# A change to a kernel

A Trainium2 kernel in raw Bass. Each change is traced through the code before it is run; then its result is given, and at the end why.

## The inputs

From the reference program:

~~~python
kernel_name = 'mk_xattn_ffn_d2_seqx_r8_96eee0'
~~~

The reference program's inputs, by name, type and shape:

~~~text
x: float32 [8, 256, 128]
ctx_1024: float32 [8, 256, 128]
itok_BxS_8_8191: int32 [8, 256]
itok_BxS2_1_8191: int32 [8, 256]
mask_BxSxS2_if1: int32 [8, 256, 256]
L0_xattn_wq_w: float32 [128, 128]
L0_xattn_wq_b: float32 [128]
L0_xattn_wk_w: float32 [128, 128]
L0_xattn_wk_b: float32 [128]
L0_xattn_wv_w: float32 [128, 128]
L0_xattn_wv_b: float32 [128]
L0_xattn_wo_w: float32 [128, 128]
L0_xattn_wo_b: float32 [128]
L0_ffn_Wg: float32 [128, 8]
L0_ffn_bg: float32 [8]
L0_ffn_W1: float32 [8, 128, 512]
L0_ffn_b1: float32 [8, 512]
L0_ffn_W2: float32 [8, 512, 128]
L0_ffn_b2: float32 [8, 128]
L1_xattn_W_q: float32 [128, 128]
L1_xattn_W_k: float32 [128, 128]
L1_xattn_W_v: float32 [128, 128]
L1_xattn_W_o: float32 [128, 128]
L1_ffn_W_fc: float32 [512, 128]
L1_ffn_W_proj: float32 [128, 512]
~~~

## The kernel

This version passes the check below. Parts that the changes do not touch are left out, as marked.

~~~python
from contextlib import ExitStack
import numpy as np
import concourse.bass as bass
from concourse import mybir
F32 = mybir.dt.float32
F16 = mybir.dt.float16
BF16 = mybir.dt.bfloat16
I32 = mybir.dt.int32
U32 = mybir.dt.uint32
ALU = mybir.AluOpType
ACT = mybir.ActivationFunctionType
AX = mybir.AxisListType
P = 128
B, S, D, H = 8, 256, 128, 16
DH = D // H
QT = S // P
NT = B * QT
HG = 4
NG = H // HG
NE, HID = 8, 512
HC = HID // P
EPS = 1e-5
STEPS, BETA = 5, 0.9
# ... lines 24 to 30 left out
M0, MROWS = 96, 3 * HG
PB0 = M0 + MROWS
K_ROWS = PB0 + 3
PARTS = 3
MASKED = -1e30
def constants():
    eye = np.eye(P, dtype=np.float32)
    before = np.triu(np.ones((P, P), np.float32), 1)
# ... lines 39 to 59 left out
    ly = {n: sem(f"L{index}_{n}") for n in names}
    ly.update(index=index, bias=index == 0, position=index == 1)
# ... lines 62 to 68 left out
def build(nc, t, out):
    with ExitStack() as ctx:
        def sb(name, shape, dt=F32):
            return ctx.enter_context(nc.sbuf_tensor(name, shape, dt))
# ... lines 73 to 76 left out
        X = sb("X", [P, NT + QT, D])
        eye = sb("eye", [P, P])
        eye16 = sb("eye16", [P, P], F16)
        head_mask = sb("head_mask", [P, HG])
        W = {}
        for L in range(2):
            for n in "qkvo":
                W[n, L] = sb(f"w{n}{L}", [P, D])
        qkb = sb("qkb", [P, 2])
        qkbs = sb("qkbs", [P, 2])
        vb = sb("vb", [P, D])
        ob = sb("ob", [P, D])
        ctxT = [sb(f"ctxT{i}", [P, S]) for i in range(2)]
        xn = [sb(f"xn{i}", [P, QT, D]) for i in range(2)]
# ... lines 91 to 98 left out
        q_hi = [sb(f"q_hi{i}", [P, S], F16) for i in range(2)]
        q_lo = [sb(f"q_lo{i}", [P, S], F16) for i in range(2)]
        k_hi, k_lo = sb("k_hi", [P, S], F16), sb("k_lo", [P, S], F16)
        k_rep = sb("k_rep", [P, NG, S], F16)
        Qt = [sb(f"Qt{i}", [P, NG, S], F16) for i in range(2)]
        Kt = [sb(f"Kt{i}", [P, H, S], F16) for i in range(2)]
# ... lines 105 to 108 left out
        mparts = [sb(f"mparts{i}", [P, QT, H, PARTS], F16) for i in range(2)]
        Pt = [sb(f"Pt{i}", [P, HG, QT * S]) for i in range(NG)]
        Osb = [sb(f"Osb{i}", [P, NG, S]) for i in range(2)]
        rc = sb("rc", [P, QT, H])
        rsum = sb("rsum", [P, QT, H])
        attn = sb("attn", [P, QT, D])
        aT = sb("aT", [P, S])
        S1 = [psum(f"S1_{i}", [P, QT, S]) for i in range(2)]
        S2 = [psum(f"S2_{i}", [P, 2, QT, S]) for i in range(2)]
        M = [psum(f"M{i}", [P, 512]) for i in range(2)]
        M16 = [m[:, :].bitcast(F16) for m in M]
        O_BANK = (1, 0, 1, 1)
# ... lines 121 to 124 left out
        pos_parts = sb("pos_parts", [P, PARTS, S], F16)
        mask_bias = sb("mask_bias", [P, NT, S], BF16)
        eye_bf = sb("eye_bf", [P, P], BF16)
        mask_min = sb("mask_min", [P, 1])
        mask_hit = sb("mask_hit", [P, 1])
        mask_any = sb("mask_any", [P, 1], I32)
        mk = {n: sem(f"mask_{n}") for n in ("raw", "own", "count", "any")}
        ly = [layer(0, sem), layer(1, sem)]
# ... lines 133 to 139 stand in the diff
        wraw = [sb(f"wraw{i}", [P, W_CHUNK, P]) for i in range(2)]
        braw = sb("braw", [P, 40])
        brest = sb("brest", [P, 40])
        bparts = sb("bparts", [P, PARTS, 40], F16)
        b1rows = sb("b1rows", [P, NE * HID], F16)
        b2rows = sb("b2rows", [P, NE * D], F16)
        ones16 = sb("ones16", [P, P], F16)
        wg = sb("wg", [P, NE])
        bg = sb("bg", [P, NE])
        xn2 = Pt[2][:, :, :].rearrange("p i (t d) -> p (i t) d", d=D)
        before = sb("before", [P, P])
# ... lines 151 to 173 left out
        zero = sb("zero", [P, D])
        xs_dram = nc.dram_tensor("sorted_x", (SLOT_TILES * P, D), F32).ap()
        ys_dram = nc.dram_tensor("sorted_y", (SLOT_TILES * P, D), F32).ap()
        gT = [sb(f"gT{i}", [P, S]) for i in range(2)]
# ... lines 178 to 181 left out
        xt = [sb(f"xt{i}", [P, D]) for i in range(2)]
        x_hl = [sb(f"x_hl{i}", [P, 2, P], F16) for i in range(2)]
        hs = [sb(f"hs{i}", [P, HID]) for i in range(2)]
        hf = [sb(f"hf{i}", [P, HID]) for i in range(2)]
        h_hi = [sb(f"h_hi{i}", [P, HID], F16) for i in range(2)]
        h_lo = [sb(f"h_lo{i}", [P, HID], F16) for i in range(2)]
        ysb = [sb(f"ysb{i}", [P, D]) for i in range(2)]
        yg = Pt[3][:, :, :].rearrange("p i (t d) -> p (i t) d", d=D)
        moe = {n: sem(f"moe_{n}") for n in (
# ... lines 191 to 208 stand in the diff
                slot_fn(s, s % 2, s)
            with eng.Fori(1, 3) as i:
                for par in range(2):
                    slot_fn(2 * i + par, par, None)
            for s in (6, 7, 8):
                slot_fn(s, s % 2, s)
        def exists(s, d):
            return s is None or 0 <= s + d < B
        def attention_on_tensor(pe, ly, masked):
            def p1(b, par, h):
# ... lines 219 to 224 left out
                if not (isinstance(b, int) and b == 0 and h < 2):
                    pe.wait_ge(ly["max_done"], 16 * b + h - 1)
                for q in range(QT):
                    mm = pe.matmul(S1[h % 2][:, q, :], Qt[par][0:K_ROWS, h // HG, q * P:(q + 1) * P],
                                   Kt[par][0:K_ROWS, h, :], start=True, stop=not masked)
                    if masked:
                        mm = pe.matmul(S1[h % 2][:, q, :], eye_bf[:, :], mask_bias[:, bass.ds(b * QT + q, 1), :]
                                       .rearrange("p t n -> p (t n)"), start=False, stop=True)
                mm.then_inc(ly["p1_done"], 1)
            def p2(b, par, pair):
                if pair % 4 == 0:
                    pe.wait_ge(ly["mT_copied"], 2 * b + pair // 4 + 1)
                if not (isinstance(b, int) and b == 0 and pair < 2):
                    pe.wait_ge(ly["exp_done"], 8 * b + pair - 1)
                for hh in range(2):
                    h = 2 * pair + hh
                    for k in range(QT):
                        mm = pe.matmul(S2[pair % 2][:, hh, k, :], Kt[par][0:K_ROWS, h, k * P:(k + 1) * P],
                                       Qt[par][0:K_ROWS, h // HG, :], start=True, stop=not masked)
                        for q in range(QT if masked else 0):
                            mm = pe.matmul(S2[pair % 2][:, hh, k, q * P:(q + 1) * P],
                                           mask_bias[:, bass.ds(b * QT + q, 1), k * P:(k + 1) * P]
                                           .rearrange("p t n -> p (t n)"), eye_bf[:, :],
                                           start=False, stop=q == QT - 1)
                mm.then_inc(ly["p2_done"], 1)
            def pv(b, par, g):
# ... lines 251 to 253 left out
                for k in range(QT):
                    for i in range(HG):
                        mm = pe.matmul(M[O_BANK[g]][32 * i:32 * i + 32, 0:S], Vt[par][:, k, HG * g + i, :],
                                       Pt[g][:, i, k * S:(k + 1) * S], start=(k == 0), stop=(k == QT - 1))
                mm.then_inc(ly["pv_done"], 1)
            def m_turn(b, par, half, bank):
                pe.wait_ge(ly["m_parts"], 2 * b + half + 1)
                for g in range(2):
                    for q in range(QT):
                        h = 8 * half + HG * g
                        mm = pe.transpose(M16[bank][0:MROWS, g * S + q * P:g * S + (q + 1) * P],
                                          mparts[par][:, q, h:h + HG, :].rearrange("p h c -> p (h c)"), eye16[:, :])
                mm.then_inc(ly["mT_done"], 1)
            def slot_fn(b, par, s):
                new, nxt, cur, old, older = (exists(s, d) for d in (2, 1, 0, -1, -2))
# ... lines 269 to 276 left out
                if new:
# ... lines 278 to 286 left out
                    for q in range(QT):
                        mm = pe.transpose(M[0][:, q * P:(q + 1) * P], xn[par][:, q, :], eye[:, :])
                    mm.then_inc(ly["xnT_done"], 1)
# ... lines 290 to 311 left out
                if nxt:
# ... lines 313 to 316 left out
                    for k in range(QT):
                        mm = pe.matmul(M[0][:, k * D:(k + 1) * D], ctxT[par1][:, k * P:(k + 1) * P],
                                       W["v", ly["index"]][:, :], start=True, stop=True)
                    mm.then_inc(ly["v_done"], 1)
                def o_turn(q):
                    for g in range(NG):
                        mm = pe.transpose(M[1][:, g * P:(g + 1) * P], Osb[par1][:, g, q * P:(q + 1) * P], eye[:, :])
                    mm.then_inc(ly["ot_done"], 1)
# ... lines 325 to 341 left out
                if old:
                    pe.wait_ge(ly["ot_norm"], 2 * b)
                    for q in range(QT):
                        mm = pe.transpose(M[1][:, q * P:(q + 1) * P], attn[:, q, :], eye[:, :])
                    mm.then_inc(ly["aT_done"], 1)
                pair(6)
                if old:
# ... lines 349 to 353 left out
                    for q in range(QT):
                        mm = pe.matmul(M[0][:, q * D:(q + 1) * D], aT[:, q * P:(q + 1) * P], W["o", ly["index"]][:, :],
                                       start=True, stop=True)
                    mm.then_inc(ly["op_done"], 1)
# ... lines 358 to 365 left out
        def attention_on_scalar(act, ly):
            def o_copy(b, par, g):
                act.wait_ge(ly["pv_done"], 4 * b + g + 1)
                act.activation(Osb[par][:, g, :], M[O_BANK[g]][:, 0:S], ACT.Copy).then_inc(ly["o_copied"], 1)
            def slot_fn(b, par, s):
                new, nxt, cur, old, older = (exists(s, d) for d in (2, 1, 0, -1, -2))
# ... lines 372 to 380 left out
                def m_copy(bb, pp, half, bank):
                    act.wait_ge(ly["mT_done"], 2 * bb + half + 1)
                    act.activation(Qt[pp][M0:M0 + MROWS, 2 * half:2 * half + 2, :].rearrange("p g n -> p (g n)"),
                                   M16[bank][0:MROWS, 0:2 * S], ACT.Copy).then_inc(ly["mT_copied"], 1)
                exp(0)
                if new:
# ... lines 387 to 389 left out
                    act.activation(xnT[:, :], M[0][:, 0:S], ACT.Copy).then_inc(ly["xnT_copied"], 1)
# ... lines 391 to 393 left out
                if new:
# ... lines 395 to 402 left out
                    act.activation(q_hi[par][:, :], qf[:, :], ACT.Copy).then_inc(ly["q_hi"], 1)
# ... lines 404 to 406 left out
                if new:
# ... lines 408 to 415 left out
                    act.activation(k_hi[:, :], kf[:, :], ACT.Copy).then_inc(ly["k_hi"], 1)
# ... lines 417 to 422 left out
                if nxt:
                    m_copy(b + 1, 1 - par, 0, 0)
                    if ly["bias"]:
                        act.wait_ge(moe[f"wraw{1 - par}"], 8 * (b + par) + 16)
                        raw = wraw[1 - par][:, :, :].rearrange("p k n -> p (k n)")
                        act.activation(raw, raw, ACT.Copy, scale=WS).then_inc(moe["scaled"], 1)
# ... lines 429 to 435 left out
                if old:
# ... lines 437 to 439 left out
                    act.activation(aT[:, :], M[1][:, 0:S], ACT.Copy).then_inc(ly["aT_copied"], 1)
# ... lines 441 to 447 left out
        def norm_stats(v, b, own, var):
            for q in range(QT):
                i = v.bn_stats(st6[:, q, :], X[:, b * QT + q, :])
            i.then_inc(own, 1)
            v.wait_ge(own, 2 * b + 1)
# ... lines 453 to 455 left out
            i.then_inc(own, 1)
            v.wait_ge(own, 2 * b + 2)
            v.tensor_scalar(ve[:, :], mv[:, :, 1], EPS, None, ALU.add).then_inc(var, 1)
# ... lines 459 to 467 left out
        def attention_on_vector(v, ly):
            def reduce(b, par, h):
                v.wait_ge(ly["p1_done"], 16 * b + h + 1)
                v.tensor_reduce(nm[par][:, :, h], S1[h % 2][:, :, :], AX.X, ALU.max, negate=True)\
                 .then_inc(ly["max_done"], 1)
            def parts(b, par, half):
                hs = slice(8 * half, 8 * half + 8)
                base = 6 * b + 3 * half
                v.wait_ge(ly["max_done"], 16 * b + 8 * half + 8)
                if not (isinstance(b, int) and b < 2):
                    v.wait_ge(ly["mT_done"], 2 * b - 3 + half)
                v.tensor_scalar(mparts[par][:, :, hs, 0], nm[par][:, :, hs], 1.0 / MROW, None, ALU.mult)\
                 .then_inc(ly["own"], 1)
                v.wait_ge(ly["own"], base + 1)
                v.scalar_tensor_tensor(mr[:, :, :], nm[par][:, :, hs], 1.0 / MROW, mparts[par][:, :, hs, 0],
                                       ALU.mult, ALU.subtract).then_inc(ly["own"], 1)
                v.wait_ge(ly["own"], base + 2)
                v.tensor_copy(mparts[par][:, :, hs, 1], mr[:, :, :]).then_inc(ly["own"], 1)
                v.wait_ge(ly["own"], base + 3)
                v.tensor_tensor(mparts[par][:, :, hs, 2], mr[:, :, :], mparts[par][:, :, hs, 1],
                                ALU.subtract).then_inc(ly["m_parts"], 1)
            def zero_m(b, par, half):
                if not (isinstance(b, int) and b < 2):
                    v.wait_ge(ly["p2_done"], 8 * (b - 2) + 4 * half + 4)
                v.memset(Qt[par][M0:M0 + MROWS, 2 * half:2 * half + 2, :], 0.0).then_inc(ly["m_zeroed"], 1)
            def o_norm(b, q):
                ot = M[1][:, :].rearrange("p (h r) -> p h r", r=32)
                v.wait_ge(ly["ot_done"], 2 * b + q + 1)
                if ly["position"]:
                    v.tensor_scalar(rsum[:, q, :], ot[:, :, DH], 1.0, None, ALU.add).then_inc(ly["ot_sum"], 1)
# ... lines 498 to 502 left out
                if q == 0 and not (isinstance(b, int) and b == 0):
                    v.wait_ge(ly["aT_done"], b)
                v.tensor_tensor(attn[:, q, :].rearrange("p (h d) -> p h d", d=DH), ot[:, :, 0:DH],
                                rc[:, q, :].unsqueeze(2).to_broadcast([P, H, DH]), ALU.mult).then_inc(ly["ot_norm"], 1)
            def slot_fn(b, par, s):
                nxt, cur, old = (exists(s, d) for d in (1, 0, -1))
                ahead = s is None or s <= 5
                def r(i):
                    if nxt:
                        reduce(b + 1, 1 - par, 2 * i)
                        reduce(b + 1, 1 - par, 2 * i + 1)
                r(0)
                if nxt:
# ... lines 516 to 521 stand in the diff
                if old and ly["bias"]:
                    for q in range(QT):
                        i = v.tensor_tensor(X[:, (b - 1) * QT + q, :], X[:, (b - 1) * QT + q, :], ob[:, :], ALU.add)
                    i.then_inc(ly["x_biased"], 1)
                r(2)
                if ahead:
                    if nxt:
                        v.wait_ge(ly["xnT_done"], b + 2)
                    norm_apply(v, b + 3, xn[1 - par], ly["xrstd"], ly["xn_ready"])
                r(3)
                if nxt:
                    parts(b + 1, 1 - par, 0)
                    v.wait_ge(ly["v_done"], b + 2)
                    if old:
                        v.wait_ge(ly["pv_done"], 4 * b)
                    src = M[0][:, 0:S].rearrange("p (k h d) -> p k h d", k=QT, h=H)
                    dst = Vt[1 - par]
                    if ly["bias"]:
                        for k in range(QT):
                            i = v.tensor_tensor(dst[:, k, :, 0:DH], src[:, k], vb[:, :].rearrange("p (h d) -> p h d", d=DH),
                                                ALU.add)
# ... lines 543 to 546 left out
                if exists(s, 2):
                    zero_m(b + 2, par, 0)
                if old:
                    o_norm(b - 1, 0)
                r(5)
                if old:
# ... lines 553 to 557 left out
                if old:
                    v.wait_ge(ly["op_done"], b)
                    if ly["bias"]:
                        v.wait_ge(ly["x_biased"], b)
                    for q in range(QT):
                        x = X[:, (b - 1) * QT + q, :]
                        i = v.tensor_tensor(x, M[0][:, q * D:(q + 1) * D], x, ALU.add)
                    i.then_inc(ly["x_added"], 1)
            slots_loop(v, slot_fn)
        def attention_on_gpsimd(pool, ly):
            def slot_fn(b, par, s):
                new, nxt, cur = (exists(s, d) for d in (2, 1, 0))
# ... lines 570 to 581 left out
                pool.tensor_tensor(q_lo[par][:, :], qf[:, :], q_hi[par][:, :], ALU.subtract).then_inc(ly["q_lo"], 1)
# ... lines 583 to 585 left out
                pool.tensor_tensor(k_lo[:, :], kf[:, :], k_hi[:, :], ALU.subtract).then_inc(ly["k_lo"], 1)
# ... lines 587 to 602 left out
        def load_weights(sp, n, par):
            sp.dma_start(wraw[par][:, :, :], t["w"][:, bass.ds(W_CHUNK * n, W_CHUNK), :]).then_inc(moe[f"wraw{par}"], 16)
# ... lines 605 to 640 left out
        def gate_on_vector(v):
# ... lines 642 to 651 left out
            v.tensor_scalar(ve_all[:, :], mv_all[:, :, 1], EPS, None, ALU.add).then_inc(moe["var"], 1)
            v.wait_ge(moe["rstd"], 1)
            for b in range(B):
# ... lines 655 to 657 left out
                ii.then_inc(moe["xn"], 1)
            v.wait_ge(moe["gm"], B)
            v.tensor_tensor(logit[:, :, :], S1[0][:, 0, 0:NT * NE].rearrange("p (t e) -> p t e", e=NE),
                            bg[:, :].unsqueeze(1).to_broadcast([P, NT, NE]), ALU.add).then_inc(moe["logit"], 1)
# ... lines 662 to 664 left out
        def gate_on_tensor(pe):
            pe.wait_ge(loaded_late, 16 * N_LATE)
            for b in range(B + 1):
                if b < B:
                    pe.wait_ge(moe["xn"], b + 1)
                    if b >= 2:
                        pe.wait_ge(moe["xTc"], b - 1)
                    for q in range(QT):
                        mm = pe.transpose(M[b % 2][:, q * P:(q + 1) * P], xn2[:, b * QT + q, :], eye[:, :])
                    mm.then_inc(moe["xT"], 1)
                if b >= 1:
                    c = b - 1
                    pe.wait_ge(moe["xTc"], b)
                    for q in range(QT):
                        i = c * QT + q
                        mm = pe.matmul(S1[0][:, 0, i * NE:(i + 1) * NE], gT[c % 2][:, q * P:(q + 1) * P], wg[:, :],
                                       start=True, stop=True)
                    mm.then_inc(moe["gm"], 1)
            pe.wait_ge(moe["onehot"], 1)
            oh = onehot[:, :, :].rearrange("p t e -> p (t e)")
            pe.matmul(M[0][:, 0:P], before[:, :], oh, start=True, stop=True).then_inc(moe["ranks"], 1)
            pe.matmul(M[1][:, 0:P], ones32[:, :], oh, start=True, stop=True).then_inc(moe["ranks"], 1)
        def gate_on_scalar(act):
            for b in range(B):
# ... lines 689 to 691 left out
                act.activation(gT[b % 2][:, :], M[b % 2][:, 0:S], ACT.Copy).then_inc(moe["xTc"], 1)
# ... lines 693 to 695 left out
        def route_on_vector(v):
            count = [0]
            def step(ins):
                ins.then_inc(moe["r"], 1)
                count[0] += 1
                v.wait_ge(moe["r"], count[0])
# ... lines 702 to 734 left out
        def biases_on_vector(v):
            v.memset(b1rows[:, :], 0.0).then_inc(moe["bsplit"], 1)
            v.memset(b2rows[:, :], 0.0).then_inc(moe["bsplit"], 1)
            v.tensor_scalar(brest[:, :], braw[:, :], WS, None, ALU.mult).then_inc(moe["bsplit"], 1)
# ... lines 739 to 741 left out
            v.tensor_tensor(brest[:, :], brest[:, :], bparts[:, 0, :], ALU.subtract).then_inc(pos_own, 1)
# ... lines 743 to 745 left out
            v.tensor_tensor(bparts[:, 2, :], brest[:, :], bparts[:, 1, :], ALU.subtract).then_inc(moe["bsplit"], 1)
            v.tensor_copy(pos_f[:, :], pos_i[:, :]).then_inc(pos_own, 1)
            v.wait_ge(pos_own, 3)
            v.tensor_scalar(pos_r[:, :], pos_f[:, :], slope[:, 0:1], SC / MROW, ALU.mult, ALU.mult).then_inc(pos_own, 1)
# ... lines 750 to 752 left out
            v.tensor_tensor(pos_r[:, :], pos_r[:, :], pos_parts[:, 0, :], ALU.subtract).then_inc(pos_own, 1)
# ... lines 754 to 756 left out
            v.tensor_tensor(pos_parts[:, 2, :], pos_r[:, :], pos_parts[:, 1, :], ALU.subtract).then_inc(pos_ready, 1)
        def mask_raw(n):
            return Pt[n][:, :, :].rearrange("p i n -> p (i n)").bitcast(I32)
        def mask_on_sync(sp):
            sp.wait_ge(ly[0]["pv_done"], NG * B)
            for n in range(2):
                sp.dma_start(mask_raw(n), t["mask"][:, n * 2048:(n + 1) * 2048]).then_inc(mk["raw"], 16)
        def mask_on_vector(v):
            v.wait_ge(mk["raw"], 32)
            for n in range(2):
                v.tensor_scalar(mask_bias[:, n * NT // 2:(n + 1) * NT // 2, :].rearrange("p t n -> p (t n)"),
                                mask_raw(n), 0.0, MASKED, ALU.is_equal, ALU.mult).then_inc(mk["own"], 1)
            v.wait_ge(mk["own"], 2)
            v.tensor_reduce(mask_min[:, :], mask_bias[:, :, :].rearrange("p t n -> p (t n)"), AX.X, ALU.min).then_inc(mk["own"], 1)
            v.wait_ge(mk["own"], 3)
            v.tensor_scalar(mask_hit[:, :], mask_min[:, :], 0.0, None, ALU.is_lt).then_inc(mk["own"], 1)
            v.wait_ge(mk["count"], 1)
            v.tensor_scalar(mask_any[:, :], S2[0][:, 0, 0, 0:1], 1.0, None, ALU.min).then_inc(mk["any"], 1)
        def mask_on_tensor(pe):
            pe.wait_ge(mk["own"], 4)
            pe.matmul(S2[0][:, 0, 0, 0:1], ones32[:, :], mask_hit[:, :], start=True, stop=True).then_inc(mk["count"], 1)
        def scatter_on_gpsimd(pool):
            pool.wait_ge(moe["slots"], 1)
            pool.wait_ge(moe["xn"], B)
            pool.wait_ge(moe["zfill"], 16)
            for i in range(NT):
                pool.indirect_dma_start(xs_dram, bass.IndirectOffsetOnAxis(ap=slot[:, i:i + 1].bitcast(U32), axis=0),
                                        xn2[:, i, :], None).then_inc(moe["scattered"], 16)
        def gather_on_gpsimd(pool):
            pool.wait_ge(moe["stored0"], 16 * ((SLOT_TILES + 1) // 2))
            pool.wait_ge(moe["stored1"], 16 * (SLOT_TILES // 2))
# ... lines 788 to 794 stand in the diff
            for s in range(-2, 4):
                slot_fn(s, s % 2, s)
            with eng.Fori(2, SLOT_TILES // 2 - 2) as i:
                for par in range(2):
                    slot_fn(2 * i + par, par, None)
            for s in range(SLOT_TILES - 5, SLOT_TILES + 1):
                slot_fn(s, s % 2, s)
        def reused(b):
            return not isinstance(b, int) or b >= 2
        def experts_on_sync(sp):
            sp.wait_ge(moe["scattered"], 16 * NT)
            sp.wait_ge(moe["slots"], 2)
            def load(j, par):
                if reused(j):
                    sp.wait_ge(moe["tT"], j - 1)
                sp.dma_start(xt[par][:, :], xs_dram.rearrange("(j p) d -> j p d", p=P)[j, :, :]).then_inc(moe[f"xt{par}"], 16)
            def store(j, par):
                sp.wait_ge(moe["ysb"], j + 1)
                sp.dma_start(ys_dram.rearrange("(j p) d -> j p d", p=P)[j, :, :], ysb[par][:, :]) \
                  .then_inc(moe[f"stored{par}"], 16)
            def slot_fn(j, par, s):
                if tile_exists(s, 4) if s is not None else True:
                    load(j + 4, par)
                if tile_exists(s, -1):
# ... lines 819 to 822 left out
        def experts_on_tensor(pe):
# ... lines 824 to 826 left out
            def expert_of(j):
                return pe.value_load(expert[0:1, bass.ds(j, 1)], min_val=0, max_val=NE - 1)
            def block(n, width=P):
                return w_hl[:, :, :, :].rearrange("p k a n -> p (k a n)")[:, bass.ds(n, width)]
            def first(j, par):
                e = expert_of(j)
                pe.wait_ge(moe["x_lo"], j + 1)
                if reused(j):
                    pe.wait_ge(moe["hs"], j - 1)
                hb = S2[par][:, :, :, :].rearrange("p a k n -> p (a k) n")
                for c in range(HC):
# ... lines 838 to 840 left out
                    mm = pe.matmul(hb[:, c, 0:P], b1rows[:, bass.ds(e * HID + c * P, P)], ones16[:, :], start=False, stop=True)
                mm.then_inc(moe["h"], 1)
            def turn(j, par):
                pe.wait_ge(moe[f"xt{par}"], 8 * (j - par) + 16)
                if reused(j):
                    pe.wait_ge(moe["x_lo"], j - 1)
                pe.transpose(M[par][:, 0:P], xt[par][:, :], eye[:, :]).then_inc(moe["tT"], 1)
            def second(j, par):
                e = expert_of(j)
                pe.wait_ge(moe["h_lo"], j + 1)
                if reused(j):
                    pe.wait_ge(moe["ysb"], j - 1)
                o = S1[par][:, :, :].rearrange("p q n -> p (q n)")
                for c in range(HC):
                    w = (W_BLOCKS // 2 + e * HC + c) * 2 * P
                    hs = slice(c * P, (c + 1) * P)
                    pe.matmul(o[:, 0:2 * D], h_hi[par][:, hs], block(w, 2 * P), start=(c == 0), stop=False)
                    pe.matmul(o[:, 0:D], h_lo[par][:, hs], block(w), start=False, stop=False)
                pe.matmul(o[:, 0:D], ones16[:, :], b2rows[:, bass.ds(e * D, D)], start=False, stop=True).then_inc(moe["y"], 1)
            def slot_fn(j, par, s):
                if tile_exists(s, 1):
                    first(j + 1, 1 - par)
                if tile_exists(s, 2):
                    turn(j + 2, par)
                if tile_exists(s, -1):
                    second(j - 1, 1 - par)
            tiles_loop(pe, slot_fn)
        def experts_on_scalar(act):
            def slot_fn(j, par, s):
                if tile_exists(s, 1):
                    act.wait_ge(moe["h"], j + 2)
                    hb = S2[1 - par][:, :, :, :].rearrange("p a k n -> p (a k) n")
                    act.activation(hs[1 - par][:, :].rearrange("p (c n) -> p c n", n=P), hb[:, :, P:2 * P], ACT.Copy) \
                       .then_inc(moe["hr"], 1)
                if tile_exists(s, 2):
                    act.wait_ge(moe["tT"], j + 3)
# ... lines 877 to 890 stand in the diff
                        act.wait_ge(moe[f"stored{1 - par}"], 8 * (j - 2 + par))
                    act.activation(ysb[1 - par][:, :], S1[1 - par][:, 0, 0:D], ACT.Copy, scale=1.0 / WS).then_inc(moe["yh"], 1)
# ... lines 893 to 898 stand in the diff
                    v.tensor_tensor(hs[1 - par][:, :].rearrange("p (c n) -> p c n", n=P), hb[:, :, 0:P],
                                    hs[1 - par][:, :].rearrange("p (c n) -> p c n", n=P), ALU.add).then_inc(moe["hs"], 1)
# ... lines 901 to 929 stand in the diff
                if reused(b):
# ... lines 931 to 966 stand in the diff
                    if not exists(s, 0):
# ... lines 968 to 979 stand in the diff
                        pe.wait_ge(ff["yc"], b - 1)
                    for q in range(QT):
                        for c in range(HC):
                            mm = pe.matmul(M[par][:, q * D:(q + 1) * D], h2[par][:, c, q * P:(q + 1) * P], wpr[:, c, :],
                                           start=(c == 0), stop=(c == HC - 1))
                    mm.then_inc(ff["y"], 1)
                if exists(s, 1):
                    pe.wait_ge(ff["xTc"], b + 2)
                    if reused(b + 1):
                        pe.wait_ge(ff["relu"], b)
                    for c in range(HC):
                        mm = pe.matmul(S2[1 - par][:, c // 2, c % 2, :], wfc[:, c * P:(c + 1) * P], gT[1 - par][:, :],
                                       start=True, stop=True)
                    mm.then_inc(ff["h"], 1)
                if exists(s, 2):
                    pe.wait_ge(ff["xn"], b + 3)
                    if reused(b + 2):
                        pe.wait_ge(ff["xTc"], b + 1)
                    for q in range(QT):
                        mm = pe.transpose(S1[par][:, q, 0:P], xn[par][:, q, :], eye[:, :])
                    mm.then_inc(ff["xT"], 1)
            ffn_loop(pe, slot_fn)
        def ffn_on_scalar(act):
            def slot_fn(b, par, s):
# ... lines 1004 to 1011 stand in the diff
                    act.activation(flat, S2[1 - par][:, :, :, :].rearrange("p a k n -> p (a k n)"), ACT.Relu) \
                       .then_inc(ff["relu"], 1)
                    act.wait_ge(ff["relu"], b + 2)
                    if reused(b + 1):
                        act.wait_ge(ff["y"], b)
                    act.activation(h2[1 - par].rearrange("p c n -> p (c n)"), flat, ACT.Square).then_inc(ff["sq"], 1)
                if exists(s, 2):
                    act.wait_ge(ff["xT"], b + 3)
                    if reused(b + 2):
# ... lines 1021 to 1026 stand in the diff
                sp.wait_ge(ff["out"], b + 1)
                sp.dma_start(out[b, :, :].rearrange("(q p) d -> p q d", p=P), fin[b % 2][:, :, :]) \
                  .then_inc(ff[f"stored{b % 2}"], 16)
            for par in range(2):
                sp.wait_ge(ff[f"stored{par}"], 16 * (B // 2))
        def rows_of_maximum(kt, g, copy):
            copy(kt[M0:P, HG * g:HG * g + HG, :], head_mask[M0:P, :].unsqueeze(2).to_broadcast([P - M0, HG, S])) \
                .then_inc(inited, 1)
        @block.sync
        def _(sp):
            first = QT * 2
            for dst, src in [(X[:, 0:first, :], t["x"][:, 0:first, :]), (W["q", 0][:, :], t["wq0"]), (W["k", 0][:, :], t["wk0"]),
                             (W["v", 0][:, :], t["wv0"])]:
                sp.dma_start(dst, src).then_inc(loaded, 16)
            sp.dma_start(X[:, first:NT, :], t["x"][:, first:NT, :]).then_inc(loaded_x, 16)
# ... lines 1042 to 1048 left out
            sp.wait_ge(inited, N_INIT)
            sp.dma_start(xs_dram.rearrange("(j p) d -> p j d", p=P), zero[:, :].unsqueeze(1).to_broadcast([P, SLOT_TILES, D])) \
# ... lines 1051 to 1063 left out
        def _(pool):
            pool.wait_ge(loaded, 16 * N_LOADS)
            pool.wait_ge(inited, N_INIT)
# ... lines 1067 to 1073 left out
        def _(act):
            for dst, src in [(eye[:, :], t["c_eye"]), (head_mask[:, :], t["c_head_mask"]), (qkb[:, :], t["qkb"]),
# ... lines 1076 to 1079 left out
            for g in range(NG):
                rows_of_maximum(Kt[1], g, lambda o, i: act.activation(o, i, ACT.Copy))
            act.wait_ge(inited, N_INIT)
            attention_on_scalar(act, ly[0])
            gate_on_scalar(act)
            experts_on_scalar(act)
            attention_on_scalar(act, ly[1])
            ffn_on_scalar(act)
        @block.vector
# ... lines 1089 to 1094 stand in the diff
            for i in range(2):
                v.memset(Qt[i][M0:P, :, :], MROW).then_inc(inited, 1)
                v.memset(Vt[i][:, :, :, :], 0.0).then_inc(vt_zeroed, 1)
            v.wait_ge(vt_zeroed, 2)
            for i in range(2):
                v.memset(Vt[i][:, :, :, DH], 1.0).then_inc(inited, 1)
            v.wait_ge(loaded, 16 * N_LOADS)
            for g in range(NG):
                rows_of_maximum(Kt[0], g, v.tensor_copy)
            v.tensor_copy(eye16[:, :], eye[:, :]).then_inc(inited, 1)
            v.tensor_copy(eye_bf[:, :], eye[:, :]).then_inc(inited, 1)
            v.tensor_scalar(qkbs[:, 0:1], qkb[:, 0:1], QK / float(np.sqrt(DH)), None, ALU.mult).then_inc(inited, 1)
            v.tensor_scalar(qkbs[:, 1:2], qkb[:, 1:2], QK, None, ALU.mult).then_inc(inited, 1)
            v.wait_ge(inited, N_INIT)
# ... lines 1109 to 1117 left out
        def _(pe):
            pe.wait_ge(loaded, 16 * N_LOADS)
            pe.wait_ge(inited, N_INIT)
# ... lines 1121 to 1131 left out
def q_order():
    return [(HG * (2 * hf + g2) + i) * DH + d for hf in range(2) for i in range(HG) for d in range(DH) for g2 in range(2)]
def k_order():
    return [(HG * g + i) * DH + d for i in range(HG) for d in range(DH) for g in range(NG)]
# ... lines 1136 to 1168 left out
~~~

## The check

Each version is built for the chip and then run in the instruction-level simulator with its race detector on. The run must end, and the outputs must be finite and agree with the reference within bounds. A version can fail by a data race, a semaphore race, a deadlock, NaN or inf, wrong values, a read of memory that it has not written, or a refusal by the build. The simulator fills memory that was never written with NaN and refuses most reads of bytes that still belong to an earlier tile.

## Change 1, to the kernel above

~~~diff
--- before.py
+++ after.py
@@ -133,7 +133,7 @@
         loaded, loaded_x, loaded_late, pos_stored = sem("loaded"), sem("loaded_x"), sem("loaded_late"), sem("pos_stored")
         inited, vt_zeroed = sem("inited"), sem("vt_zeroed")
         N_LOADS, N_LATE = 10, 20
-        N_INIT = 5 + 2 + 2 + 2 * NG + 4
+        N_INIT = 6 + 2 + 2 + 2 * NG + 4
         pos_dram = nc.dram_tensor("pos_parts_dram", (B, H, PARTS, S), F16).ap()
         pos_own, pos_ready = sem("pos_own"), sem("pos_ready")
         w_hl = sb("w_hl", [P, W_BLOCKS, 2, P], F16)
@@ -191,18 +191,19 @@
             "wraw0", "wraw1", "split", "scaled", "w_hi", "bsplit", "brows", "zfill",
             "norm_own", "var", "rstd", "xn", "xT", "xTc", "gm", "logit",
             "r", "exp", "gate", "onehot", "ranks", "slots", "scattered", "tT", "x_hi", "x_lo", "h", "hr", "hs", "hf",
-            "h_hi", "h_lo", "y", "yh", "ysb", "gathered", "x", "xt0", "xt1", "stored0", "stored1")}
+            "h_hi", "h_lo", "y", "yh", "ysb", "gathered_first", "gathered", "x", "xt0", "xt1", "stored0", "stored1")}
         wfc = sb("wfc", [P, HID])
         wpr = sb("wpr", [P, HC, D])
         hr, h2 = ([Pt[n][:, 2 * i:2 * i + 2, :].rearrange("p a (k n) -> p (a k) n", k=QT) for i in range(2)]
                   for n in range(2))
-        ymem = [sb(f"ymem{i}", [P, S]) for i in range(2)]
-        mem = [sb(f"mem{i}", [P, S]) for i in range(2)]
-        acc = sb("acc", [P, S])
+        mem = [Pt[2 + i][:, :, :].rearrange("p i (k n) -> p (i k) n", n=S) for i in range(2)]
+        spike = [sb(f"spike{i}", [P, STEPS, S], F16) for i in range(2)]
+        above = sb("above", [P, STEPS, S])
+        minus_one = sb("minus_one", [P, 1])
         tmp = sb("tmp", [P, S])
         fin = [sb(f"fin{i}", [P, QT, D]) for i in range(2)]
         ff = {n: sem(f"ff_{n}") for n in ("norm_own", "var", "rstd", "xn", "xT", "xTc", "h", "relu", "sq", "y",
-                                          "yc", "own", "acc", "out", "stored0", "stored1")}
+                                          "yc", "mem", "above", "spike", "count", "out", "stored0", "stored1")}
         block = ctx.enter_context(nc.Block())
         def slots_loop(eng, slot_fn):
             for s in (-3, -2, -1, 0, 1):
@@ -516,6 +517,9 @@
                     zero_m(b + 1, 1 - par, 1)
                 if s == -1 and ly["bias"]:
                     v.wait_ge(loaded_x, 16)
+                if s == -1 and not ly["bias"]:
+                    v.wait_ge(moe["gathered"], 16 * (NT - 2 * QT))
+                    add_experts(v, 2 * QT, NT)
                 if ahead:
                     norm_stats(v, b + 3, ly["norm_own"], ly["xvar"])
                 r(1)
@@ -788,7 +792,7 @@
             for i in range(NT):
                 pool.indirect_dma_start(yg[:, i, :], None, ys_dram,
                                         bass.IndirectOffsetOnAxis(ap=slot[:, i:i + 1].bitcast(U32), axis=0)) \
-                    .then_inc(moe["gathered"], 16)
+                    .then_inc(moe["gathered_first" if i < 2 * QT else "gathered"], 16)
         def tile_exists(s, d):
             return s is None or 0 <= s + d < SLOT_TILES
         def tiles_loop(eng, slot_fn):
@@ -877,14 +881,16 @@
                     if reused(j + 2):
                         act.wait_ge(moe["h"], j + 1)
                     act.activation(x_hl[par][:, 0, :], M[par][:, 0:P], ACT.Copy).then_inc(moe["x_hi"], 1)
+                if tile_exists(s, 0):
+                    if reused(j):
+                        act.wait_ge(moe["y"], j - 1)
+                    act.wait_ge(moe["hf"], j + 1)
+                    act.activation(h_hi[par][:, :], hf[par][:, :], ACT.Copy).then_inc(moe["h_hi"], 1)
                 if tile_exists(s, 1):
                     act.wait_ge(moe["hs"], j + 2)
                     if reused(j + 1):
                         act.wait_ge(moe["h_lo"], j)
-                        act.wait_ge(moe["y"], j)
                     act.activation(hf[1 - par][:, :], hs[1 - par][:, :], ACT.Silu, scale=1.0 / WS).then_inc(moe["hf"], 1)
-                    act.wait_ge(moe["hf"], j + 2)
-                    act.activation(h_hi[1 - par][:, :], hf[1 - par][:, :], ACT.Copy).then_inc(moe["h_hi"], 1)
                 if tile_exists(s, -1):
                     act.wait_ge(moe["y"], j)
                     if reused(j - 1):
@@ -893,6 +899,9 @@
             tiles_loop(act, slot_fn)
         def experts_on_vector(v):
             def slot_fn(j, par, s):
+                if tile_exists(s, 0):
+                    v.wait_ge(moe["h_hi"], j + 1)
+                    v.tensor_tensor(h_lo[par][:, :], hf[par][:, :], h_hi[par][:, :], ALU.subtract).then_inc(moe["h_lo"], 1)
                 if tile_exists(s, 1):
                     v.wait_ge(moe["hr"], j + 2)
                     hb = S2[1 - par][:, :, :, :].rearrange("p a k n -> p (a k) n")
@@ -901,29 +910,26 @@
                 if tile_exists(s, 2):
                     v.wait_ge(moe["x_hi"], j + 3)
                     v.tensor_tensor(x_hl[par][:, 1, :], M[par][:, 0:P], x_hl[par][:, 0, :], ALU.subtract).then_inc(moe["x_lo"], 1)
-                if tile_exists(s, 1):
-                    v.wait_ge(moe["h_hi"], j + 2)
-                    v.tensor_tensor(h_lo[1 - par][:, :], hf[1 - par][:, :], h_hi[1 - par][:, :], ALU.subtract) \
-                     .then_inc(moe["h_lo"], 1)
                 if tile_exists(s, -1):
                     v.wait_ge(moe["yh"], j)
                     v.scalar_tensor_tensor(ysb[1 - par][:, :], S1[1 - par][:, 0, D:2 * D], 1.0 / WS, ysb[1 - par][:, :],
                                            ALU.mult, ALU.add).then_inc(moe["ysb"], 1)
             tiles_loop(v, slot_fn)
             v.wait_ge(moe["gate"], 1)
-            for i in range(NT):
-                if i % QT == 0:
-                    v.wait_ge(moe["gathered"], 16 * NT)
+            v.wait_ge(moe["gathered_first"], 16 * 2 * QT)
+            add_experts(v, 0, 2 * QT)
+        def add_experts(v, start, end):
+            for i in range(start, end):
                 ii = v.scalar_tensor_tensor(X[:, i, :], yg[:, i, :], gate[:, i:i + 1], X[:, i, :], ALU.mult, ALU.add)
             ii.then_inc(moe["x"], 1)
-            v.wait_ge(moe["x"], 1)
+            v.wait_ge(moe["x"], 2 if start else 1)
         def ffn_loop(eng, slot_fn):
             for s in (-2, -1, 0, 1):
                 slot_fn(s, s % 2, s)
             with eng.Fori(1, 3) as i:
                 for par in range(2):
                     slot_fn(2 * i + par, par, None)
-            for s in (6, 7):
+            for s in (6, 7, 8):
                 slot_fn(s, s % 2, s)
         def ffn_on_vector(v):
             def apply(b, par):
@@ -931,36 +937,29 @@
                     v.wait_ge(ff["xT"], b - 1)
                 norm_apply(v, b, xn[par], ff["rstd"], ff["xn"])
             def membrane(b, par, nxt):
-                base = 12 * b
-                y = ymem[par][:, :]
+                base = 2 * (STEPS - 1) * b
                 v.wait_ge(ff["yc"], b + 1)
-                if not isinstance(b, int) or b >= 1:
-                    v.wait_ge(ff["out"], b)
-                v.tensor_scalar(acc[:, :], y, 1.0, None, ALU.is_gt).then_inc(ff["own"], 1)
-                v.scalar_tensor_tensor(tmp[:, :], y, BETA, y, ALU.mult, ALU.add).then_inc(ff["own"], 1)
-                v.wait_ge(ff["own"], base + 2)
-                v.scalar_tensor_tensor(mem[1][:, :], y, 1.0, tmp[:, :], ALU.is_gt, ALU.subtract, reverse1=True) \
-                    .then_inc(ff["own"], 1)
-                for k in range(2, STEPS):
-                    old = mem[(k - 1) % 2][:, :]
-                    v.wait_ge(ff["own"], base + 3 * k - 3)
-                    v.scalar_tensor_tensor(tmp[:, :], old, BETA, y, ALU.mult, ALU.add).then_inc(ff["own"], 1)
-                    v.scalar_tensor_tensor(acc[:, :], old, 1.0, acc[:, :], ALU.is_gt, ALU.add).then_inc(ff["own"], 1)
-                    v.wait_ge(ff["own"], base + 3 * k - 2)
-                    v.scalar_tensor_tensor(mem[k % 2][:, :], old, 1.0, tmp[:, :], ALU.is_gt, ALU.subtract, reverse1=True) \
-                        .then_inc(ff["own"], 1)
+                if reused(b):
+                    v.wait_ge(ff["above"], STEPS * (b - 1))
+                for k in range(1, STEPS):
+                    if k > 1:
+                        v.wait_ge(ff["mem"], base + 2 * k - 2)
+                    elif not isinstance(b, int) or b >= 1:
+                        v.wait_ge(ff["mem"], base)
+                    v.scalar_tensor_tensor(tmp[:, :], mem[par][:, k - 1, :], BETA, mem[par][:, 0, :], ALU.mult, ALU.add) \
+                        .then_inc(ff["mem"], 1)
+                    v.wait_ge(ff["mem"], base + 2 * k - 1)
+                    v.scalar_tensor_tensor(mem[par][:, k, :], mem[par][:, k - 1, :], 1.0, tmp[:, :], ALU.is_gt, ALU.subtract,
+                                           reverse1=True).then_inc(ff["mem"], 1)
                     if k == 2 and nxt:
                         apply(b + 2, par)
-                v.wait_ge(ff["own"], base + 12)
-                v.scalar_tensor_tensor(acc[:, :], mem[(STEPS - 1) % 2][:, :], 1.0, acc[:, :], ALU.is_gt, ALU.add) \
-                    .then_inc(ff["acc"], 1)
-                v.wait_ge(ff["acc"], b + 1)
+            def result(b, par):
+                v.wait_ge(ff["count"], b + 1)
                 if reused(b):
                     v.wait_ge(ff[f"stored{par}"], 8 * (b - par))
-                for q in range(QT):
-                    i = v.scalar_tensor_tensor(fin[par][:, q, :], acc[:, q * D:(q + 1) * D], 1.0 / STEPS,
-                                               X[:, b * QT + q, :], ALU.mult, ALU.add)
-                i.then_inc(ff["out"], 1)
+                v.scalar_tensor_tensor(fin[par][:, :, :].rearrange("p q d -> p (q d)"), M[par][:, S:2 * S], 1.0 / STEPS,
+                                       X[:, bass.ds(QT * b, QT), :].rearrange("p q d -> p (q d)"),
+                                       ALU.mult, ALU.add).then_inc(ff["out"], 1)
             def slot_fn(b, par, s):
                 if exists(s, 2):
                     norm_stats(v, b + 2, ff["norm_own"], ff["var"])
@@ -968,12 +967,22 @@
                         apply(b + 2, par)
                 if exists(s, 0):
                     membrane(b, par, exists(s, 2))
+                if exists(s, -1):
+                    result(b - 1, 1 - par)
             ffn_loop(v, slot_fn)
         def ffn_on_gpsimd(pool):
             for b in range(B):
                 norm_root(pool, b, ff["var"], ff["rstd"])
         def ffn_on_tensor(pe):
             def slot_fn(b, par, s):
+                if exists(s, -1):
+                    pe.wait_ge(ff["spike"], STEPS * b)
+                    if reused(b - 1):
+                        pe.wait_ge(ff["out"], b - 2)
+                    for k in range(STEPS):
+                        mm = pe.matmul(M[1 - par][:, S:2 * S], eye16[:, :], spike[1 - par][:, k, :], start=(k == 0),
+                                       stop=(k == STEPS - 1))
+                    mm.then_inc(ff["count"], 1)
                 if exists(s, 0):
                     pe.wait_ge(ff["sq"], b + 1)
                     if reused(b):
@@ -1004,8 +1013,8 @@
                 if exists(s, 0):
                     act.wait_ge(ff["y"], b + 1)
                     if reused(b):
-                        act.wait_ge(ff["acc"], b - 1)
-                    act.activation(ymem[par][:, :], M[par][:, 0:S], ACT.Copy).then_inc(ff["yc"], 1)
+                        act.wait_ge(ff["mem"], 2 * (STEPS - 1) * (b - 1))
+                    act.activation(mem[par][:, 0, :], M[par][:, 0:S], ACT.Copy).then_inc(ff["yc"], 1)
                 if exists(s, 1):
                     flat = hr[1 - par].rearrange("p c n -> p (c n)")
                     act.wait_ge(ff["h"], b + 2)
@@ -1021,6 +1030,15 @@
                         act.wait_ge(ff["h"], b + 1)
                     act.activation(gT[par][:, :].rearrange("p (q n) -> p q n", q=QT), S1[par][:, :, 0:P], ACT.Copy) \
                        .then_inc(ff["xTc"], 1)
+                if exists(s, 0):
+                    for k in range(STEPS):
+                        if k:
+                            act.wait_ge(ff["mem"], 2 * (STEPS - 1) * b + 2 * k)
+                        act.activation(above[:, k, :], mem[par][:, k, :], ACT.Relu, bias=minus_one[:, :]).then_inc(ff["above"], 1)
+                        if k == 0 and reused(b):
+                            act.wait_ge(ff["count"], b - 1)
+                        act.wait_ge(ff["above"], STEPS * b + k + 1)
+                        act.activation(spike[par][:, k, :], above[:, k, :], ACT.Sign).then_inc(ff["spike"], 1)
             ffn_loop(act, slot_fn)
         def ffn_on_sync(sp):
             for b in range(B):
@@ -1089,6 +1107,7 @@
         def _(v):
             v.memset(X[:, NT:NT + QT, :], 0.0).then_inc(inited, 1)
             v.memset(mhalf[:, :], -0.5).then_inc(inited, 1)
+            v.memset(minus_one[:, :], -1.0).then_inc(inited, 1)
             v.memset(zero[:, :], 0.0).then_inc(inited, 1)
             v.memset(ones32[:, :], 1.0).then_inc(inited, 1)
             v.memset(ones16[:, :], 1.0).then_inc(inited, 1)
~~~

### Trace

1. The hunks, in order.
   - `N_INIT` goes from 5 to 6 in its first term.
   - The semaphores become `gathered_first` plus `gathered`. In `ff`, `own` and `acc` give way to `mem`, `above`, `spike`, `count`.
   - `ymem`, `acc` and the old `mem` go. `mem[i]` becomes a view of `Pt[2+i]`; `spike`, `above`, `minus_one` are new.
   - Layer 1's vector slot -1 adds experts for tiles 4..15. The gather splits its semaphore at i < 4.
   - Expert `h_hi` and `h_lo` move one slot later.
   - `add_experts` is factored out, and `ffn_loop` gains slot 8.
   - `membrane` is rewritten and `result` added. Tensor gains a count group in `M[1-par][:, S:2*S]`.
   - Scalar copies y into `mem[par][:, 0, :]` and gains the above/spike loop. The `minus_one` memset is added.

2. `N_INIT`: one added memset, `v.memset(minus_one[:, :], -1.0).then_inc(inited, 1)`, matches one more in the constant. ScalarE waits on `inited` before `attention_on_scalar`, so `minus_one` is written before its first read.

3. Gather: 4 DMAs raise `gathered_first` to 64, and `16 * 2 * QT` = 64. The other 12 raise `gathered` to 192, and `16 * (NT - 2 * QT)` = 192. Each wait needs every increment, so partial completions cannot meet it.

4. Are tiles 4..15 of X updated before layer 1 uses them? Slots -3 and -2 run `norm_stats` on b = 0 and 1, tiles 0..3, added earlier. Slot -1 adds the rest before `norm_stats(v, 2)`, and `v.wait_ge(moe["x"], 2 ...)` closes the add. Could layer 1's exp overwrite `yg`, which is `Pt[3]`, first? The exp follows `p2`, which waits for `mT_copied`. That follows `m_parts`, produced by `parts` later in the same vector slot. Closed.

5. Expert reorder. `h_hi(j)` waits `hf >= j+1`, raised in slot j-1, and `y >= j-1`, meaning `second(j-2)` has finished reading this buffer. For j=0 and j=1 no reuse exists. `hf(j+1)` overwrites the buffer of j-1 after `h_lo >= j`, which follows `h_hi(j-1)`. Vector `h_lo(j)` waits `h_hi >= j+1`; that scalar instruction sits behind `hr(j+1)` and `x_hi(j+2)`, needing `first(j+1)` and `turn(j+2)`. Those need `x_lo >= j+2` and `hs >= j`, raised in vector slot j-1 or before. No cycle. At the last tile slot, `tile_exists(s, 0)` still holds, and the final slot only stores. Closed.

6. Views: `Pt` is [128, 4, 512], so `mem[i]` is [128, 8, 256] and k = 0..4 fits. `hr` and `h2` use `Pt[0]` and `Pt[1]`, so there is no overlap. The old attention reads of `Pt[2]` and `Pt[3]` are matmuls ahead of `ff["y"]` on TensorE. The Trainium skill says matmuls complete in program order, so the y signal covers them.

7. `membrane` counts: base = 8b. k=1 raises base+1, waits base+1, raises base+2; k=2 waits base+2; k=4 ends at base+8. At k=1, b≥1 waits `mem >= base`, so `tmp` is free. For reuse, `above >= 5(b-1)` covers scalar's reads of batch b-2. Scalar's `mem >= 8(b-1)` covers vector's reads of slice 0. Closed.

8. Values: spike is Sign(Relu(m-1)), 1 where m>1 and otherwise 0. The five slices summed through `eye16` give the count, scaled by 1/5 plus X, as before. The operands are F16 on both sides with an fp32 PSUM output of 256 columns. Legal.

9. Who orders scalar's first read of `mem[par][:, 0, :]`? The write is `act.activation(mem[par][:, 0, :], M[par][:, 0:S], ACT.Copy).then_inc(ff["yc"], 1)`. The read is `act.activation(above[:, k, :], mem[par][:, k, :], ACT.Relu, ...)` at k=0, where `if k:` skips the only wait. Scalar never waits on `yc`; vector and tensor do.

10. Trips for step 9. Slot 0: between write and read stands `act.wait_ge(ff["relu"], b + 2)`; this waits for a later scalar instruction, so the copy may be held complete. Slot 3 is the same. Slot 7: `exists(7, 1)` tests 8 < 8, false; `exists(7, 2)` is false. The copy into `mem[1][:, 0, :]` is followed directly by the Relu reading the same bytes, no wait between. The Trainium skill's vector page reports a same-engine read-after-write as stale without a semaphore, a ScalarE accumulator output feeding the next `scale` among its cases. The kernel itself waits in such places: `ff["relu"]` before `Square`, `ff["above"]` before Sign. This read is unordered with its write on every schedule.

11. PSUM: count(b-1) goes to `M[1-par]` columns 256..511, and vector's `result(b-1)` reads it. Next slot, tensor writes y(b+1) into columns 0..255 of that same bank. What holds y(b+1) behind the read? It waits `sq` and `yc >= b`. The preceding count(b) waits `spike >= 5(b+1)` and `out >= b-1`, which covers only `result(b-2)`. Spikes of b follow `membrane(b)`, but `result(b-1)` comes after `membrane(b)` on vector. With b=1: y(2) in `M[0]` is ordered only behind spikes of 1, while `result(0)` reading `M[0]` raises `out` to 1, a value count(1) does not need (`reused(1)` is false). Nothing orders the two. The PSUM page of the Trainium skill says TensorE writing and VectorE reading one bank and quadrant collide even at disjoint columns. Timing may keep them apart, since scalar has a Relu and a Sign to run meanwhile.

12. Remaining: `spike[par]` reuse waits `count >= b-1`, covering count(b-2). Count(b-1)'s columns wait `out >= b-2`, covering `result(b-3)`. `fin` reuse waits its store. Slot 8 supplies count(7) and result(7). No deadlock appears.

13. Weighing: the unordered copy-then-Relu in slot 7 is certain from the printed lines, and the unordered bank pair of step 11 is a second fault of the same class. Values, counts and deadlock checks close. The forecast is that the race detector reports a data race, most likely on `mem[1][:, 0, :]`.

Verdict before the run: it fails with a data race (chance of passing: 8 in 100).

### Result

The version failed with a data race.

~~~text
PsumBankConflict: PSUM bank conflict (core 0): PE WRITE(M0) and the earlier DVE READ(M0) both use PSUM bank 6, partitions 0-31, and nothing orders them: the earlier instruction is DVE instruction #981 and engine PE is only synchronized with DVE instructions through #980.
Prior Instruction I-4122 : DVE TensorScalarPtr wait:S[ff_count]>=1 out=[dt.float32@fin0_set:[[256, 128], [1, 256]]] in=[dt.float32@M0_set+256:[[512, 128], [1, 256]], 0.2, dt.float32@X_set:[[2304, 128], [1, 256]]] op0=AluOpType.mult reverse0=False op1=AluOpType.add reverse1=False apply_transpose=False is_tensor_scalar_addr=False is_scalar_tensor_tensor=True is_tensor_tensor_scan=False negate_second_output=False  update:S[ff_out]++1
Current Instruction I-10932 :  PE Matmult wait:S[ff_yc]>=R[PE_tmp_10929] out=[dt.float32@M0_set:[[512, 128], [1, 128]]] in=[dt.float32@wpr_set:[[512, 128], [1, 128]], dt.float32@Pt1_set:[[2048, 128], [1, 128]]] start_tensor_calc=True stop_tensor_calc=False tile_size=(128, 128) tile_position=(0, 0) 
~~~

## Trying a fix

Step 11 found this: PE's y(2) write (I-10932) into bank 6 is unordered with DVE #981, `result(0)`, reading `M0`; PE knows DVE only through #980. y(b) must wait `out >= b - 1`. Steps 9 and 10's unguarded copy-to-Relu read needs a `yc` wait too.

~~~diff
--- before.py
+++ after.py
@@ -988,4 +988,5 @@
                     if reused(b):
                         pe.wait_ge(ff["yc"], b - 1)
+                        pe.wait_ge(ff["out"], b - 1)
                     for q in range(QT):
                         for c in range(HC):
@@ -1035,4 +1036,6 @@
                         if k:
                             act.wait_ge(ff["mem"], 2 * (STEPS - 1) * b + 2 * k)
+                        else:
+                            act.wait_ge(ff["yc"], b + 1)
                         act.activation(above[:, k, :], mem[par][:, k, :], ACT.Relu, bias=minus_one[:, :]).then_inc(ff["above"], 1)
                         if k == 0 and reused(b):
~~~

Before y(b), `out >= b - 1` covers `result(b-2)`, the last DVE read of that bank. That result needs count(b-2) and membrane(b-1), neither of which needs y(b), so no cycle arises. The `yc` wait at k = 0 counts the copy just issued and closes slot 7. No space or increment is added. The remaining risk is a fault in the later slots, which the stopped run never reached. Chance of passing: 90 in 100.

The patched version passed the check.

With both waits in place the run reports no race or deadlock and the values agree; it was not run on a chip. The patch cures the bank conflict by ordering y(b) behind `result(b-2)`. The `yc` wait was never tested alone.

## Why change 1 failed

The deciding rule, from the Trainium skill's PSUM page, is per bank and quadrant, so disjoint columns do not help. Before change 1 the feed-forward's only reader of the bank was ScalarE's copy, which `yc` covers, and `fin` came from `acc` in SBUF. The page says an overlap raises an error and spoils reads. Whether the two overlap on a chip is not run: a Relu, a Sign and five matmuls come between.

The trace in hindsight. The forecast of a data race was right. Its first-ranked cause was not the one reported: step 11 holds the reported pair, yet step 13 put it second. False in step 11: "(`reused(1)` is false)"; slot 2 is built in the loop, where `reused` returns true for a b that is not a Python int, so count(1) does wait on `out`, but at 0, and the conclusion stands. False in step 5: "the final slot only stores"; `tile_exists(s, -1)` also runs `second` and the `ysb` instructions there, which does not change that step's conclusion. False in step 13: "most likely on `mem[1][:, 0, :]`"; the conflict shows at the first loop trip, b = 2, long before slot 7. The copy-then-Relu pair of steps 9 and 10 was never run without a wait: the failing run stopped before slot 7, and the patched version has the `yc` wait ahead of that Relu. Whether the checker would have reported it stays open. The counts in steps 3, 5, 7 and 12 recount correctly.

To carry over. When a change puts a second result into the free columns of a PSUM bank, check that each later TensorE write to that bank in the reader's 32-partition quadrants, at any columns, is ordered behind the new reader on the other engine, directly or through other waits, with the first reuse counted by hand.
